# Pipeline prologue of the image-column turn, slot-index buffering for the row scatter, and ordering of the top-k index search

A Trainium2 kernel in raw Bass, reviewed for correctness before it was run.

## The reference

~~~python
import numpy as np
import jax
import jax.numpy as jnp
def _softmax(x, axis=-1):
    return jax.nn.softmax(x, axis=axis)
def _gelu(x):
    return jax.nn.gelu(x, approximate=True)
def _silu(x):
    return jax.nn.silu(x)
def _sigmoid(x):
    return jax.nn.sigmoid(x)
def _layernorm(x, axis=-1, eps=1e-05):
    m = jnp.mean(x, axis=axis, keepdims=True)
    v = jnp.var(x, axis=axis, keepdims=True)
    return (x - m) / jnp.sqrt(v + eps)
def _scatter_add(tgt, idx, src, axis=0):
    return tgt.at[idx].add(src)
def _segment_sum(src, seg, n):
    return jax.ops.segment_sum(src, seg, n)
kernel_name = 'mk_early_fusion_d1_tok_img512_r4_da2f59'
def setup_inputs(seed: int=0):
    np.random.seed(seed)
    _w = jnp.asarray
    def _rec_inputs():
        import jax
        import jax.numpy as jnp
        _rk = jax.random.key(seed)
        x = -0.000121822 + 0.999869 * jax.random.normal(jax.random.fold_in(_rk, 1), (128, 3, 196, 196), jnp.float32)
        txt = 0.322801 + 1.18033 * jax.random.normal(jax.random.fold_in(_rk, 2), (128, 128, 128), jnp.float32)
        return (x, txt)
    x, txt = _rec_inputs()
    def _L0_tok_setup():
        import jax, jax.numpy as jnp
        import numpy as np
        B, C, H, N_P, HID = (64, 3, 196, 14, 128)
        P = H // N_P
        IN_DIM = C * P * P
        SEQ = N_P * N_P + 1
        def sinusoidal_position(length, d):
            pos = jnp.arange(length, dtype=jnp.float32)[:, None]
            i = jnp.arange(d)[None, :]
            angle = pos / jnp.power(10000.0, (2 * (i // 2)).astype(jnp.float32) / d)
            return jnp.where(i % 2 == 0, jnp.sin(angle), jnp.cos(angle)).astype(jnp.float32)
        key = jax.random.key(seed)
        k_img, k_w, k_b, k_tok = jax.random.split(key, 4)
        img = jax.random.normal(k_img, (B, C, H, H), dtype=jnp.float32)
        W = jax.random.normal(k_w, (HID, IN_DIM), dtype=jnp.float32) / np.sqrt(IN_DIM)
        b = jax.random.normal(k_b, (HID,), dtype=jnp.float32) * 0.01
        token = jax.random.uniform(k_tok, (1, HID), dtype=jnp.float32)
        pos = sinusoidal_position(SEQ, HID)
        return {'img': img, 'W': W, 'b': b, 'token': token, 'pos': pos}
    _L0_tok_all = _L0_tok_setup()
    _L0_tok_in = {k: v for k, v in _L0_tok_all.items() if k in ('W', 'b', 'token', 'pos')}
    del _L0_tok_all
    def _L0_attn_setup():
        import jax, jax.numpy as jnp
        import numpy as np
        import math
        B, L, D = (2, 512, 128)
        N_SETS, PLANES = (4, 8)
        key = jax.random.key(seed)
        ks = jax.random.split(key, 10)
        s = 1.0 / math.sqrt(D)
        return {'x': jax.random.normal(ks[0], (B, L, D), jnp.float32), 'Wk': jax.random.normal(ks[1], (D, N_SETS * PLANES), jnp.float32) * s, 'bk': jnp.zeros((N_SETS * PLANES,), jnp.float32), 'Wq': jax.random.normal(ks[2], (D, N_SETS * PLANES), jnp.float32) * s, 'bq': jnp.zeros((N_SETS * PLANES,), jnp.float32), 'Wv': jax.random.normal(ks[3], (D, D), jnp.float32) * s, 'bv': jnp.zeros((D,), jnp.float32), 'set_weights': jax.random.normal(ks[4], (N_SETS,), jnp.float32), 'pos_freqs': jax.random.uniform(ks[5], (PLANES,), jnp.float32), 'Wg': jax.random.normal(ks[6], (D, D), jnp.float32) * s, 'bg': jnp.zeros((D,), jnp.float32), 'pos_weight': jax.random.normal(ks[7], (1,), jnp.float32), 'Wo': jax.random.normal(ks[8], (D, D), jnp.float32) * s, 'bo': jnp.zeros((D,), jnp.float32)}
    _L0_attn_all = _L0_attn_setup()
    _L0_attn_in = {k: v for k, v in _L0_attn_all.items() if k in ('Wk', 'bk', 'Wq', 'bq', 'Wv', 'bv', 'set_weights', 'pos_freqs', 'Wg', 'bg', 'pos_weight', 'Wo', 'bo')}
    del _L0_attn_all
    def _L0_ffn_setup():
        import jax, jax.numpy as jnp
        import numpy as np
        E = 64
        K = 2
        D = 128
        H = 64
        NSH = 2
        ROUTE_SCALE = 2.5
        CAP = 256
        STD = 0.02
        key = jax.random.key(seed)
        ks = jax.random.split(key, 8)
        x = jax.random.normal(ks[0], (4, 512, D), dtype=jnp.float32)
        gate_w = jax.random.normal(ks[1], (E, D), dtype=jnp.float32) * STD
        w1 = jax.random.normal(ks[2], (E, D, H), dtype=jnp.float32) * STD
        w3 = jax.random.normal(ks[3], (E, D, H), dtype=jnp.float32) * STD
        w2 = jax.random.normal(ks[4], (E, H, D), dtype=jnp.float32) * STD
        sw1 = jax.random.normal(ks[5], (D, H * NSH), dtype=jnp.float32) * STD
        sw3 = jax.random.normal(ks[6], (D, H * NSH), dtype=jnp.float32) * STD
        sw2 = jax.random.normal(ks[7], (H * NSH, D), dtype=jnp.float32) * STD
        return {'x': x, 'gate_w': gate_w, 'w1': w1, 'w3': w3, 'w2': w2, 'sw1': sw1, 'sw3': sw3, 'sw2': sw2}
    _L0_ffn_all = _L0_ffn_setup()
    _L0_ffn_in = {k: v for k, v in _L0_ffn_all.items() if k in ('gate_w', 'w1', 'w3', 'w2', 'sw1', 'sw3', 'sw2')}
    del _L0_ffn_all
    return {'x': x, 'txt': txt, 'L0_tok_W': _L0_tok_in['W'], 'L0_tok_b': _L0_tok_in['b'], 'L0_tok_token': _L0_tok_in['token'], 'L0_tok_pos': _L0_tok_in['pos'], 'L0_attn_Wk': _L0_attn_in['Wk'], 'L0_attn_bk': _L0_attn_in['bk'], 'L0_attn_Wq': _L0_attn_in['Wq'], 'L0_attn_bq': _L0_attn_in['bq'], 'L0_attn_Wv': _L0_attn_in['Wv'], 'L0_attn_bv': _L0_attn_in['bv'], 'L0_attn_set_weights': _L0_attn_in['set_weights'], 'L0_attn_pos_freqs': _L0_attn_in['pos_freqs'], 'L0_attn_Wg': _L0_attn_in['Wg'], 'L0_attn_bg': _L0_attn_in['bg'], 'L0_attn_pos_weight': _L0_attn_in['pos_weight'], 'L0_attn_Wo': _L0_attn_in['Wo'], 'L0_attn_bo': _L0_attn_in['bo'], 'L0_ffn_gate_w': _L0_ffn_in['gate_w'], 'L0_ffn_w1': _L0_ffn_in['w1'], 'L0_ffn_w3': _L0_ffn_in['w3'], 'L0_ffn_w2': _L0_ffn_in['w2'], 'L0_ffn_sw1': _L0_ffn_in['sw1'], 'L0_ffn_sw3': _L0_ffn_in['sw3'], 'L0_ffn_sw2': _L0_ffn_in['sw2']}
def reference(x, txt, L0_tok_W, L0_tok_b, L0_tok_token, L0_tok_pos, L0_attn_Wk, L0_attn_bk, L0_attn_Wq, L0_attn_bq, L0_attn_Wv, L0_attn_bv, L0_attn_set_weights, L0_attn_pos_freqs, L0_attn_Wg, L0_attn_bg, L0_attn_pos_weight, L0_attn_Wo, L0_attn_bo, L0_ffn_gate_w, L0_ffn_w1, L0_ffn_w3, L0_ffn_w2, L0_ffn_sw1, L0_ffn_sw3, L0_ffn_sw2):
    import jax
    import jax.numpy as jnp
    def _L0_tok_ref(img, W, b, token, pos):
        import jax, jax.numpy as jnp
        import numpy as np
        B, C, H, N_P, HID = (64, 3, 196, 14, 128)
        P = H // N_P
        IN_DIM = C * P * P
        SEQ = N_P * N_P + 1
        def sinusoidal_position(length, d):
            pos = jnp.arange(length, dtype=jnp.float32)[:, None]
            i = jnp.arange(d)[None, :]
            angle = pos / jnp.power(10000.0, (2 * (i // 2)).astype(jnp.float32) / d)
            return jnp.where(i % 2 == 0, jnp.sin(angle), jnp.cos(angle)).astype(jnp.float32)
        Bn = img.shape[0]
        patches = img.reshape(Bn, C, N_P, P, N_P, P)
        patches = patches.transpose(0, 2, 4, 1, 3, 5).reshape(Bn, N_P * N_P, IN_DIM)
        tokens = jnp.einsum('bsd,hd->bsh', patches, W) + b
        cls = jnp.broadcast_to(token[None, :, :], (Bn, 1, HID))
        out = jnp.concatenate([cls, tokens], axis=1) + pos
        return out
    def _L0_attn_ref(x, Wk, bk, Wq, bq, Wv, bv, set_weights, pos_freqs, Wg, bg, pos_weight, Wo, bo):
        import jax, jax.numpy as jnp
        import numpy as np
        import math
        B, L, D = (2, 512, 128)
        N_SETS, PLANES = (4, 8)
        Bx, Lx, Dx = x.shape
        pi = jnp.float32(math.pi)
        key_phase = jnp.tanh(x @ Wk + bk) * pi
        query_phase = jnp.tanh(x @ Wq + bq) * pi
        key_ph = jnp.exp(1j * key_phase.astype(jnp.complex64)).reshape(Bx, Lx, N_SETS, PLANES)
        qry_ph = jnp.exp(1j * query_phase.astype(jnp.complex64)).reshape(Bx, Lx, N_SETS, PLANES)
        V = (x @ Wv + bv).astype(jnp.complex64)
        weights = jax.nn.softmax(set_weights, axis=0)
        total = jnp.zeros((Bx, Lx, Dx), jnp.float32)
        for s in range(N_SETS):
            bound = key_ph[:, :, s, :, None] * V[:, :, None, :]
            memory = jnp.cumsum(bound, axis=1)
            retrieved = (memory * jnp.conj(qry_ph[:, :, s, :, None])).sum(axis=2).real
            total = total + weights[s] * retrieved
        pos = jnp.arange(Lx, dtype=jnp.float32)[:, None]
        pos_phase = pos * pos_freqs * (2.0 * pi)
        pos_ph = jnp.exp(1j * pos_phase.astype(jnp.complex64))
        bound_pos = pos_ph[None, :, :, None] * V[:, :, None, :]
        memory_pos = jnp.cumsum(bound_pos, axis=1)
        retrieved_pos = (memory_pos * jnp.conj(pos_ph)[None, :, :, None]).sum(axis=2).real
        gate = jax.nn.sigmoid(x @ Wg + bg)
        pos_contrib = jax.nn.sigmoid(pos_weight[0]) * retrieved_pos
        total = gate * total + (1.0 - gate) * pos_contrib
        positions = jnp.arange(1, Lx + 1, dtype=jnp.float32)
        norm = jnp.sqrt(positions * PLANES)[None, :, None]
        return x + total / norm @ Wo + bo
    def _L0_ffn_ref(x, gate_w, w1, w3, w2, sw1, sw3, sw2):
        import jax, jax.numpy as jnp
        import numpy as np
        E = 64
        K = 2
        D = 128
        H = 64
        NSH = 2
        ROUTE_SCALE = 2.5
        CAP = 256
        STD = 0.02
        bs, slen, d = x.shape
        xf = x.reshape(-1, d)
        logits = xf @ gate_w.T
        scores = jax.nn.sigmoid(logits.astype(jnp.float32))
        top_scores, top_idx = jax.lax.top_k(scores, K)
        top_scores = top_scores / (top_scores.sum(-1, keepdims=True) + 1e-20)
        top_scores = top_scores * ROUTE_SCALE
        flat_e = top_idx.reshape(-1)
        x_pairs = jnp.repeat(xf, K, axis=0)
        oh = jax.nn.one_hot(flat_e, E, dtype=jnp.int32)
        pos = jnp.take_along_axis(jnp.cumsum(oh, axis=0), flat_e[:, None], axis=1)[:, 0] - 1
        buf = jnp.zeros((E, CAP, d), dtype=xf.dtype).at[flat_e, pos].set(x_pairs, mode='drop')
        h = jax.nn.silu(jnp.einsum('ecd,edh->ech', buf, w1)) * jnp.einsum('ecd,edh->ech', buf, w3)
        y = jnp.einsum('ech,ehd->ecd', h, w2)
        valid = (pos < CAP)[:, None]
        y_pairs = jnp.where(valid, y[flat_e, jnp.minimum(pos, CAP - 1)], 0.0)
        routed = (y_pairs.reshape(-1, K, d) * top_scores[..., None].astype(xf.dtype)).sum(axis=1)
        shared = jax.nn.silu(xf @ sw1) * (xf @ sw3) @ sw2
        return (shared + routed).reshape(bs, slen, d)
    h = _L0_tok_ref(x, L0_tok_W, L0_tok_b, L0_tok_token, L0_tok_pos)
    h = jnp.concatenate([h, txt], axis=1)
    h = h + _L0_attn_ref(_layernorm(h, axis=-1), L0_attn_Wk, L0_attn_bk, L0_attn_Wq, L0_attn_bq, L0_attn_Wv, L0_attn_bv, L0_attn_set_weights, L0_attn_pos_freqs, L0_attn_Wg, L0_attn_bg, L0_attn_pos_weight, L0_attn_Wo, L0_attn_bo)
    h = h + _L0_ffn_ref(_layernorm(h, axis=-1), L0_ffn_gate_w, L0_ffn_w1, L0_ffn_w3, L0_ffn_w2, L0_ffn_sw1, L0_ffn_sw3, L0_ffn_sw2)
    return h
_drawn_inputs = setup_inputs
def setup_inputs(seed=0):
    import zlib
    import numpy as np
    out = dict(_drawn_inputs(seed))
    spreads = {'L0_attn_bk': (0.0, 0.1),
     'L0_attn_bq': (0.0, 0.298),
     'L0_attn_bv': (0.0, 0.1),
     'L0_attn_bg': (0.0, 0.8),
     'L0_attn_bo': (0.0, 0.1)}
    factors = {'L0_tok_b': 7.261,
     'L0_attn_pos_freqs': 8.0,
     'L0_ffn_gate_w': 8.0,
     'L0_ffn_w1': 8.0,
     'L0_ffn_w3': 8.0,
     'L0_ffn_w2': 8.0,
     'L0_ffn_sw1': 8.0,
     'L0_ffn_sw3': 8.0,
     'L0_ffn_sw2': 8.0}
    for name, (base, spread) in spreads.items():
        noise = np.random.default_rng([zlib.crc32(name.encode()), seed]).standard_normal(out[name].shape)
        drawn = base * np.exp(spread * noise) if base else spread * noise
        out[name] = jnp.asarray(drawn.astype(out[name].dtype))
    for name, factor in factors.items():
        out[name] = (out[name] * factor).astype(out[name].dtype)
    return out
~~~

## The kernel before

This version failed with a data race:

~~~text
RaceCondition: Single-core race (core 0)
READ(img) without proper synchronization with prior op WRITE(img) that updates s_xin1 to 112, but this READ only waited on s_xin1 >= 96. The prior op is SDMA packets on HWDGE queue of SP (qSPDynamicHW) engines 0,1,2,3,4,5,6,7,8,9,10,11,12,13 (#60 on engine 0).
Prior Instruction I-124 :  SP DMACopy wait:S[a_d2]>=2 out=[dt.float32@img_set+2744:[[12152, 14], [196, 14], [1, 196]]] in=[dt.float32@in_x_set+691488:[[196, 14], [2744, 14], [1, 196]]] queue=qSPDynamicHW mode=Copy oob_is_err=True cce_op=AluOpType.bypass single_packet=False ant_dge_precooked=True  update:S[s_xin1]+=16
Current Instruction I-1749 : ACT Activation wait:S[s_spread10]>=32 out=[dt.float32@img_set+6468:[[12152, 84], [1, 980]]] in=[dt.float32@img_set+2749:[[12152, 84], [1, 5], [14, 196]], 0, 1, 0] func=ActivationFunctionType.Copy  update:S[a_d1]++1
~~~

Parts that the change does not touch are left out, as marked.

~~~python
from contextlib import ExitStack
import numpy as np
import concourse.bass as bass
from concourse import mybir
F32 = mybir.dt.float32
BF16 = mybir.dt.bfloat16
I32 = mybir.dt.int32
U32 = mybir.dt.uint32
ALU = mybir.AluOpType
ACT = mybir.ActivationFunctionType
AX = mybir.AxisListType
B, C, H, G = 128, 3, 196, 14
P = H // G
D = 128
NIMG = G * G + 1
NTXT = 128
L = NIMG + NTXT
SETS, PLANES = 4, 8
HF = SETS * PLANES
E, TOPK, CAP, FH = 64, 2, 256, 64
PAIRS = B // 2
TILE = 128
TILES = [(0, TILE), (TILE, NIMG - TILE), (NIMG, NTXT)]
NT = len(TILES)
T1 = TILES[1][1]
CP = C * P
XW = G * H
PATCHES = G * G
CHUNKS = [(0, 5), (5, 5), (10, 4)]
COPIES = 3
SHIFT = 5
KROWS = COPIES * CP
W_COL, E_COL, P_COL, T_COL = D, D + 2, D + 4, D + 6
ROW = D + 7
SLOTS = E * CAP
TOKENS = B * L
SPARE = 4 * TILE
LN_EPS = 1e-5
ROUTE = 2.5
SIG_M1 = 1.0 / (1.0 + float(np.exp(1.0)))
PI_LOW = 3.1415925
TWO_PI = float(np.float32(2.0) * np.float32(np.pi))
# ... lines 43 to 45 left out
ROUND = 1.5 * 2.0**23
FAR = 1.0e6
CONST = {}
# ... lines 49 to 53 left out
CW = _at
# ... lines 55 to 82 left out
class Pair:
# ... lines 84 to 93 left out
    def runs(self):
        return self.j is not None or 0 <= self.c < PAIRS
    def count(self):
        return self.c + 1 if self.j is None else self.four + (self.c + 1)
# ... lines 98 to 104 left out
SKEW = 3
AHEAD = 3
HEAD = 8
# ... lines 108 to 119 left out
def wait(eng, sem, pair, back=0):
    q = pair.back(back)
    if q.j is not None or 0 <= q.c < PAIRS:
        eng.wait_ge(sem, q.count())
def wait_dma(eng, sems, pair, each, back=0):
    q = pair.back(back)
    if q.j is not None or q.c >= 0:
        n = len(sems)
        eng.wait_ge(sems[q.c % n], q.uses(n) * (16 * each))
# ... lines 129 to 152 left out
def wait_expert(eng, sem, pair, back=0, each=1):
    n = pair.number() + (1 - back)
    if not pair.fixed() or n > 0:
        eng.wait_ge(sem, n * each)
def is_first(pair):
# ... lines 158 to 160 left out
def program(nc, t, out, slots_d):
    ctx = ExitStack()
    with ctx:
        def sb(name, shape, dt=F32):
            return ctx.enter_context(nc.sbuf_tensor(name, shape, dt))
        def sem(name):
            return ctx.enter_context(nc.semaphore(name))
# ... lines 168 to 205 left out
        pw_col = sb("pw_col", [128, 1])
        neg_half = sb("neg_half", [128, 2 * NT])
        img = sb("img", [128, 2 * XW + XW + 2 * 2 * SHIFT * PATCHES])
        raw = img[0:2 * CP, 0:2 * XW].rearrange("p (u w) -> p u w", u=2)
        cols = img[0:2 * CP, 2 * XW:3 * XW].rearrange("p (b t) -> p b t", b=P)
        xk = img[0:KROWS, 3 * XW:].rearrange("p (u s m t) -> p u s m t", u=2, s=2, m=SHIFT)
        h_t = sb("h_t", [D, 2, 2 * TILE])
        h = sb("h", [128, 2, 2, NT, D])
        xh = sb("xh", [128, 2 * NT, D])
        st1 = sb("st1", [128, 2, 2 * NT, 6])
        ms1 = sb("ms1", [128, 2, 2 * NT])
        dm1 = sb("dm1", [128, 2 * NT])
        m21 = sb("m21", [128, 2 * NT])
        dd1 = sb("dd1", [128, 2 * NT])
        vs1 = sb("vs1", [128, 2 * NT])
        ve1 = sb("ve1", [128, 2, 2 * NT])
        rs1 = sb("rs1", [128, 2, 2 * NT])
        nb1 = sb("nb1", [128, 2, 2 * NT])
        hbo = sb("hbo", [128, 2, 2 * NT, D])
        x_t = sb("x_t", [D, 2, L])
        ph_t = sb("ph_t", [128, 2, L])
        ph_a = sb("ph_a", [128, 2, L])
        kq = sb("kq", [128, 2, 2, L])
        qn = sb("qn", [128, 2, L])
        v = sb("v", [128, 2, 2, NT, D])
        gt = sb("gt", [D, 2, L])
        a_t = sb("a_t", [128, 2, 2, L])
        gpos = sb("gpos", [D, 2, L])
        gsets = sb("gsets", [D, 2, L])
        tot = sb("tot", [D, 2, L])
        h2 = sb("h2", [128, 2, 2 * NT, D])
        st2 = sb("st2", [128, 2, 2 * NT, 6])
        ms2 = sb("ms2", [128, 2, 2 * NT])
        dm2 = sb("dm2", [128, 2 * NT])
        m22 = sb("m22", [128, 2 * NT])
        dd2 = sb("dd2", [128, 2 * NT])
        vs2 = sb("vs2", [128, 2 * NT])
        ve2 = sb("ve2", [128, 2, 2 * NT])
        rs2 = sb("rs2", [128, 2, 2 * NT])
        nb2 = sb("nb2", [128, 2, 2 * NT])
        xs = sb("xs", [128, 4, 2 * NT, ROW])
        x2_t = sb("x2_t", [D, 2, L])
        lg_t = sb("lg_t", [2 * E, L])
        lg = sb("lg", [128, 2 * NT, E])
        top = sb("top", [128, 2 * NT, 8])
        topi = sb("topi", [128, 2 * NT, 8], U32)
        hot = sb("hot", [128, 2, 2 * NT, E], BF16)
        both = sb("both", [128, 2 * NT + 1, E], BF16)
        cnt = sb("cnt", [128, 2 * NT, E], BF16)
        picked = sb("picked", [128, 2, 2 * NT, E], BF16)
        over = sb("over", [128, 2, 2 * NT])
        slotf = sb("slotf", [128, 2, 2 * NT])
        slot = sb("slot", [128, 2, 2, 2 * NT], I32)
        carry = sb("carry", [128, 2, E])
        lo = sb("lo", [128, 2 * NT, 2])
        hi = sb("hi", [128, 2 * NT, 2])
        slo = sb("slo", [128, 2 * NT, 2])
        thi = sb("thi", [128, 2 * NT, 2])
        rlo = sb("rlo", [128, 2 * NT, 2])
        sgl = sb("sgl", [128, 2 * NT, 2])
        sg = sb("sg", [128, 2 * NT, 2])
        ssum = sb("ssum", [128, 2 * NT])
        sinv = sb("sinv", [128, 2 * NT])
        sl = sb("sl", [D, 2, L])
        su = sb("su", [D, 2, L])
        fin = sb("fin", [128, 2, 2 * NT, D])
        flat_a = a_t[:, :, :, :].rearrange("p s a l -> p (s a l)")
        w_raw = flat_a[:, 0:CP * P].rearrange("p (a b) -> p a b", b=P)
        w_pad = flat_a[:, CP * P:CP * P + SHIFT * KROWS].rearrange("p (m k) -> p m k", k=KROWS)
        ph = kq[0:40, :, :, :].rearrange("p u s l -> p (u s) l")
        init_rows = sb("init_rows", [128, 8, ROW])
        flat_x = img
        at = [0]
        def part(*shape):
            n = int(np.prod(shape))
            a = flat_x[:, at[0]:at[0] + n]
            at[0] += n
            names = "abcd"[:len(shape)]
            return a.rearrange(f"p ({' '.join(names)}) -> p {' '.join(names)}", **dict(zip(names, shape)))
        spare = sb("spare", [128, 3])
        rows = part(4, 4, ROW)
        w13 = part(4, 2, 2 * FH)
        w2 = part(4, D)
        xe_t = part(2, 4 * TILE)
        ae = part(2, CAP)
        ge = part(2, CAP)
        ecur = sb("ecur", [128, 2, 4])
        esel = sb("esel", [128, 4])
        ewd = sb("ewd", [128, 4])
        ewm = sb("ewm", [128, 4])
        ew = sb("ew", [128, 2, 4])
        epd = sb("epd", [128, 2])
        esum = sb("esum", [128, 2])
        edif = sb("edif", [128, 2])
        epm = sb("epm", [128, 2])
        esame = sb("esame", [128, 2])
        eplace = sb("eplace", [128, 2])
        emate = sb("emate", [128, 2])
        ekept = sb("ekept", [128, 2])
        edump = sb("edump", [128, 2])
        emove = sb("emove", [128, 2])
        etokf = sb("etokf", [128, 2, 4])
        etok = sb("etok", [128, 4, 4], I32)
        ye = part(4, 4, D)
        mate = part(4, 2, CAP)
        ysum = part(4, 2, D)
        bank = ctx.enter_context(nc.psum_tensor("bank", [128, 8, 512], F32))
        s_const, s_wload, s_init, s_small = sem("s_const"), sem("s_wload"), sem("s_init"), sem("s_small")
# ... lines 314 to 320 left out
        names = """pe_tok pe_th pe_tx pe_k pe_q pe_v pe_g pe_sc pe_pf pe_pa pe_ta1 pe_ta pe_tx2 pe_f1 pe_lgt pe_f3 pe_lg pe_wo pe_o
            v_ht v_bnt v_st1 v_mm1 v_dd1 v_vs1 v_ve1 v_nb1 v_qn v_v v_ma v_mb v_w v_u v_tot v_hb v_hbo v_h2 v_st2 v_mm2 v_dd2
            v_vs2 v_ve2 v_nb2 v_su v_max v_lohi v_imax v_idx v_hot v_both v_cnt v_pick v_place v_over v_slot v_fin
            v_rlo v_sgl v_sg v_ssum v_sinv v_meta
            a_d0 a_d1 a_d2 a_h a_xh a_xt a_thk a_thq a_abs a_sin a_g a_x2 a_x2t a_lgt a_sl a_lg a_small
            p_rs1 p_rs2 p_go""".split()
        S = {n: sem(n) for n in names}
        enames = """e_tr e_xt e_z e_silu e_g e_y0 e_sel e_wd e_wm e_w e_cur e_spare e_yv e_comb e_sum
            e_rows e_prep e_psum e_same e_pm e_place e_mate e_mt e_kept e_move e_tok""".split()
        X = {n: sem(n) for n in enames}
# ... lines 331 to 333 left out
        N_W = 6
        N_SMALL = 4
        N_LATE = 8 + 4 + 6 + 3
# ... lines 337 to 339 left out
        def _(sp):
# ... lines 341 to 347 left out
            def late_loads():
# ... lines 349 to 359 left out
                sp.dma_start(bo_row[:, :], row("L0_attn_bo", D)).then_inc(s_late, 16)
            def empty_slots(part):
                sp.wait_ge(s_pre_p, 3)
                init_v = slots_d.rearrange("(n i p) r -> n p i r", p=128, i=8)
                for n in range(part * SLOTS // (128 * 8 * 2), (part + 1) * SLOTS // (128 * 8 * 2)):
                    sp.dma_start(init_v[n], init_rows[:, :, :]).then_inc(s_init, 16)
                if part == 1:
                    sp.dma_start(out[TOKENS:TOKENS + SPARE, :].rearrange("(i p) d -> p i d", p=128), init_rows[:, 0:4, 0:D])\
                        .then_inc(s_init, 16)
            def load(q):
                n = q.number()
                for i in range(2):
                    one = t["x"][bass.ds(n * 2 + i, 1)] if q.j is not None else t["x"][2 * q.c + i:2 * q.c + i + 1]
                    for c in range(C):
                        src = one[:, c].rearrange("o (g r) w -> r (o g) w", r=P)
                        dst = raw[i * CP + c * P:i * CP + (c + 1) * P, q.u, :].rearrange("r (g w) -> r g w", w=H)
                        sp.dma_start(dst, src).then_inc(s_xin[q.u], 16)
            def text(q):
# ... lines 378 to 380 left out
                n = q.number()
                txt = t["txt"][bass.ds(n * 2, 2)] if q.j is not None else t["txt"][2 * q.c:2 * q.c + 2]
                sp.dma_start(h[:, q.u, :, 2, :], txt.rearrange("s p d -> p s d")).then_inc(s_txt[q.u], 16)
            def spread(q, n):
# ... lines 385 to 389 left out
            def store(q):
                sp.wait_ge(S["v_fin"], q.count())
                n = q.number()
                o = out[bass.ds(n * (2 * L), 2 * L), :] if q.j is not None else out[q.c * 2 * L:(q.c + 1) * 2 * L, :]
                o = o.rearrange("(s l) d -> l s d", s=2)
                f = fin[:, q.u, :, :].rearrange("p (s t) d -> p t s d", s=2)
                for i, (t0, nt) in enumerate(TILES):
                    sp.dma_start(o[t0:t0 + nt], f[0:nt, i]).then_inc(s_store[q.u], 16)
            def body(k):
                if k.back(-1).runs():
# ... lines 400 to 406 left out
                    load(k.back(-3))
                if k.back(3).runs():
                    store(k.back(3))
                if k.back(-2).runs():
                    wait(sp, S["pe_tok"], k.back(-2), 2)
                    spread(k.back(-2), 0)
                    spread(k.back(-2), 2)
                if first(k.back(-2)):
                    late_loads()
                for part in range(2):
                    if first(k.back(part + 1)):
                        empty_slots(part)
            steps(sp, body, -AHEAD)
            for x in range(4):
                sp.wait_ge(s_scat[x], 16 * 4 * NT * (PAIRS // 4))
            for u in range(2):
                sp.wait_ge(s_store[u], 16 * NT * (PAIRS // 2))
            rows_v = slots_d.rearrange("(a q p) r -> a p q r", p=128, q=4)
            w13_v = [t[n].rearrange("(a e) d h -> a d e h", e=2) for n in ("L0_ffn_w1", "L0_ffn_w3")]
            w2_v = t["L0_ffn_w2"].rearrange("(a e) h d -> a (e h) d", e=2)
            def fetch(q):
                n, b = q.number(), q.load
                wait_expert(sp, X["e_y0"], q, 4)
                wait_expert(sp, X["e_prep"], q, 4)
                one = lambda v: (v[n:n + 1] if q.fixed() else v[bass.ds(n, 1)])
                sp.dma_start(rows[:, b, :, :], one(rows_v).rearrange("o p q r -> (o p) q r")).then_inc(e_load[b], 16)
                for i in range(2):
                    sp.dma_start(w13[:, b, i, :].rearrange("p (e h) -> p e h", e=2),
                                 one(w13_v[i]).rearrange("o d e h -> (o d) e h")).then_inc(e_load[b], 16)
                sp.dma_start(w2[:, b, :], one(w2_v).rearrange("o k d -> (o k) d")).then_inc(e_load[b], 16)
            expert_pairs(sp, fetch)
        @block.gpsimd
        def _(pool):
            g = nc.gpsimd
            g.memset(neg_half[:, :], -0.5)
            g.memset(freq[:, :], 0.0).then_inc(s_pre_p, 1)
            g.memset(init_rows[:, :, 0:E_COL], 0.0).then_inc(s_pre_p, 1)
            g.memset(init_rows[:, :, E_COL:P_COL], -1.0)
            g.memset(init_rows[:, :, P_COL:T_COL], 0.0)
            pool.wait_ge(s_const, 16)
            g.tensor_copy(init_rows[:, :, T_COL], cst("dump")).then_inc(s_pre_p, 1)
            pool.wait_ge(s_pre_p, 3)
            def rstd(ve, rs, q, s_ve, s_rs):
                wait(pool, s_ve, q)
                g.tensor_tensor(out=rs[:, q.u], in0=ve[:, q.u], in1=neg_half[:, :], op=ALU.pow).then_inc(s_rs, 1)
            def scatter(q, parts):
                for part in parts:
                    s, i = part // NT, part % NT
                    nt = TILES[i][1]
                    for r in range(TOPK):
                        g.indirect_dma_start(
                            out=slots_d, out_offset=bass.IndirectOffsetOnAxis(
                                ap=slot[0:nt, q.u, r, part:part + 1], axis=0),
                            in_=xs[0:nt, q.x, part, :], in_offset=None, bounds_check=SLOTS - 1,
                            oob_is_err=False).then_inc(s_scat[q.x], 16)
            def body(k):
                if k.back(2).runs():
                    rstd(ve2, rs2, k.back(2), S["v_ve2"], S["p_rs2"])
                if k.runs():
                    rstd(ve1, rs1, k, S["v_ve1"], S["p_rs1"])
                if k.back(4).runs():
                    scatter(k.back(4), (1, 2, 3, 4, 5))
                if k.back(3).runs():
                    wait(pool, S["v_slot"], k, 3)
                    wait(pool, S["v_meta"], k, 3)
                    if first(k.back(3)):
                        pool.wait_ge(s_init, 16 * (SLOTS // 1024 + 1))
                    wait(pool, S["p_go"], k, 4)
                    g.tensor_tensor(out=spare[:, 2:3], in0=neg_half[:, 0:1], in1=neg_half[:, 1:2], op=ALU.add)\
                        .then_inc(S["p_go"], 1)
                    scatter(k.back(3), (0,))
            steps(pool, body)
            for u in range(2):
                pool.wait_ge(s_store[u], 16 * NT * (PAIRS // 2))
            last_row = pool.to_reg(TOKENS + SPARE - 1)
            def add(q):
                wait_expert(pool, X["e_yv"], q)
                wait_expert(pool, X["e_spare"], q, 1)
                wait_expert(pool, e_add, q, 1, 64)
                g.tensor_tensor(out=spare[:, 0:1], in0=neg_half[:, 0:1], in1=neg_half[:, 1:2], op=ALU.add)\
                    .then_inc(X["e_spare"], 1)
                for m in range(4):
                    src = ysum[:, q.load, m, :] if m < 2 else ye[:, q.load, m, :]
                    g.indirect_dma_start(
                        out=out, out_offset=bass.IndirectOffsetOnAxis(ap=etok[:, q.load, m:m + 1], axis=0),
                        in_=src, in_offset=None, bounds_check=last_row,
                        compute_op=ALU.add).then_inc(e_add, 16)
            expert_pairs(pool, add)
            pool.wait_ge(e_add, (E // 2) * 64)
        @block.scalar
        def _(act):
            a = nc.scalar
            def turn_columns(q, n):
                b0, nb = CHUNKS[n]
                wait_dma(act, s_xin, q, 2 * C)
                wait_dma(act, s_spread[n], q, 2, 1)
                a.activation(cols[:, b0:b0 + nb, :],
                             raw[:, q.u, :].rearrange("p (t b) -> p b t", b=P)[:, b0:b0 + nb, :], ACT.Copy)\
                    .then_inc(S[f"a_d{n}"], 1)
            act.wait_ge(s_pre_p, 1)
            for i in range(2):
                act.dma_start(freq[i * 32:i * 32 + PLANES, :], colr("L0_attn_pos_freqs")).then_inc(s_small, 16)
            act.dma_start(setw[:, :], row("L0_attn_set_weights", SETS)).then_inc(s_small, 16)
            act.dma_start(pw_col[:, :], row("L0_attn_pos_weight", 1)).then_inc(s_small, 16)
            for c in range(2):
                for n in (0, 2, 1):
                    turn_columns(Pair(None, None, c), n)
            act.wait_ge(s_pre_v, 2)
            a.activation(setx[:, SETS:2 * SETS], setx[:, 0:SETS], ACT.Exp, accum_out=wcol[:, 1:2]).then_inc(s_pre_a, 1)
            a.activation(wcol[:, 2:3], pw_col[:, :], ACT.Exp, scale=-1.0).then_inc(s_pre_a, 1)
            act.wait_ge(s_pre_v, 3)
            a.activation(feat[0:PLANES, :], ph[0:PLANES, 1, :], ACT.Sin)
            a.activation(feat[32:40, :], ph[32:40, 1, :], ACT.Sin).then_inc(s_pre_a, 1)
            act.wait_ge(s_setup, 1)
            def image_rows(k):
                act.wait_ge(S["pe_th"], k.count())
                wait(act, S["v_hb"], k, 2)
                wait(act, S["v_st1"], k, 2)
                wait(act, S["a_xh"], k, 2)
                a.activation(h[:, k.u, :, 0:2, :], bank[:, 7, :].rearrange("p (s t d) -> p s t d", s=2, t=2),
                             ACT.Copy).then_inc(S["a_h"], 1)
            def normal_2(z):
                act.wait_ge(S["v_nb2"], z.count())
                wait_dma(act, s_scat, z, 4 * NT, 4)
                wait(act, S["pe_tx2"], z, 2)
                for i in range(2 * NT):
                    ins = a.activation(xs[:, z.x, i, 0:D], h2[:, z.u, i, :], ACT.Identity,
                                       bias=nb2[:, z.u, i:i + 1], scale=rs2[:, z.u, i:i + 1])
                ins.then_inc(S["a_x2"], 1)
            def columns_2(z):
                act.wait_ge(S["pe_tx2"], z.count())
                wait(act, S["pe_f3"], z, 1)
                a.activation(x2_t[:, :, :], bank[:, 0:2, 0:L], ACT.Copy).then_inc(S["a_x2t"], 1)
            def normal_1(k):
                act.wait_ge(S["v_nb1"], k.count())
                wait(act, S["pe_tx"], k, 1)
                wait(act, S["v_hb"], k, 1)
                for i in range(2 * NT):
                    ins = a.activation(xh[:, i, :], h[:, k.u, i // NT, i % NT, :], ACT.Identity,
                                       bias=nb1[:, k.u, i:i + 1], scale=rs1[:, k.u, i:i + 1])
                ins.then_inc(S["a_xh"], 1)
            def logit_columns(z):
                act.wait_ge(S["pe_lgt"], z.count())
                wait(act, S["pe_lg"], z, 1)
                a.activation(lg_t[:, :], bank[:, 1, 0:L], ACT.Copy).then_inc(S["a_lgt"], 1)
            def shared_silu(z):
                act.wait_ge(S["pe_f1"], z.count())
                wait(act, S["v_su"], z, 1)
                a.activation(sl[:, :, :], bank[:, 3:5, 0:L], ACT.Silu).then_inc(S["a_sl"], 1)
            def columns_1(k):
                act.wait_ge(S["pe_tx"], k.count())
                wait(act, S["pe_g"], k, 1)
                wait(act, S["pe_v"], k, 1)
                a.activation(x_t[:, :, :], bank[:, 1:3, 0:L], ACT.Copy).then_inc(S["a_xt"], 1)
            def logit_rows(z):
                act.wait_ge(S["pe_lg"], z.count())
                wait(act, S["v_imax"], z, 1)
                a.activation(lg[:, :, :].rearrange("p (s t) e -> p t s e", s=2),
# ... lines 565 to 635 left out
        def _(pe):
# ... lines 637 to 700 left out
            def counts(w):
# ... lines 702 to 706 left out
                for i in range(2 * NT):
                    nt = TILES[i % NT][1]
                    src = both[0:nt, i:i + 1, :].to_broadcast([nt, n - 1 - i, E])
                    ins = mm(bank[:, 3, (i + 1) * E:n * E], ones[0:nt, :], src, start=False, stop=(i == 2 * NT - 1))
                ins.then_inc(S["pe_pf"], 1)
            def position_out(y, s):
                for i, (t0, nt) in enumerate(TILES):
                    c0 = (0, L, L + L - TILE)[i]
                    ins = mm(bank[:, 2 + s, t0:L], v[0:nt, y.u, s, i, :], pos_a[0:nt, c0:c0 + L - t0],
                             start=(i == 0), stop=(i == NT - 1))
                return ins
# ... lines 718 to 724 left out
            def phase_out(y, s):
                for i, (t0, nt) in enumerate(TILES):
                    c0 = (0, L, L + L - TILE)[i]
                    ins = mm(bank[:, 5 + s, t0:L], v[0:nt, y.u, s, i, :],
                             a_t[0:nt, s].rearrange("p a l -> p (a l)")[:, c0:c0 + L - t0],
                             start=(i == 0), stop=(i == NT - 1))
                return ins
# ... lines 732 to 738 left out
            def transpose_2(z):
                pe.wait_ge(S["a_x2"], z.count())
                wait(pe, S["v_fin"], z, 1)
                for s in range(2):
                    for i, (t0, nt) in enumerate(TILES):
                        ins = tr(bank[:, s, t0:t0 + nt], xs[0:nt, z.x, s * NT + i, 0:D], ident[0:nt, 0:nt])
                ins.then_inc(S["pe_tx2"], 1)
            def shared_3b(z):
# ... lines 747 to 763 left out
            def transpose_1(k):
# ... lines 765 to 767 left out
                for s in range(2):
                    for i, (t0, nt) in enumerate(TILES):
                        ins = tr(bank[:, 1 + s, t0:t0 + nt], xh[0:nt, s * NT + i, :], ident[0:nt, 0:nt])
                ins.then_inc(S["pe_tx"], 1)
            def logit_rows(z):
# ... lines 773 to 876 left out
            def expert(q):
                if is_first(q):
                    turn(q)
                    hidden(q)
                if not is_last(q):
                    turn(q.next())
                if not is_first(q):
                    combine(q, 1)
                result(q)
                if not is_last(q):
                    hidden(q.next())
                else:
# ... lines 889 to 891 left out
        def _(dve):
            vv = nc.vector
            TS, TT, STT = vv.tensor_scalar, vv.tensor_tensor, vv.scalar_tensor_tensor
# ... lines 895 to 989 left out
            def one_hot(w):
                dve.wait_ge(S["v_idx"], w.count())
                wait(dve, S["v_pick"], w, 1)
                for r in range(2):
                    ins = TT(hot[:, r, :, :], cst("iota")[:, 0:E].rearrange("p (o e) -> p o e", o=1).to_broadcast([128, 2 * NT, E]),
                             xs[:, w.x, :, E_COL + r:E_COL + r + 1].to_broadcast([128, 2 * NT, E]), ALU.is_equal)
                ins.then_inc(S["v_hot"], 1)
            def either(w):
                dve.wait_ge(S["v_hot"], w.count())
                wait(dve, S["pe_pf"], w, 1)
                TT(both[:, 0:2 * NT, :], hot[:, 0, :, :], hot[:, 1, :, :], ALU.add).then_inc(S["v_both"], 1)
            def image_stats(k):
                dve.wait_ge(S["a_h"], k.count())
                for i in (0, 1, NT, NT + 1):
                    ins = vv.bn_stats(st1[:, k.u, i, :], h[:, k.u, i // NT, i % NT, :])
                ins.then_inc(S["v_st1"], 1)
            def add_shared(w):
                dve.wait_ge(S["pe_o"], w.count())
                wait_dma(dve, s_store, w, NT, 2)
                TT(fin[:, w.u].rearrange("p (s t) d -> p s (t d)", s=2), bank[:, 0:2, 0:NT * D],
                   h2[:, w.u].rearrange("p (s t) d -> p s (t d)", s=2), ALU.add).then_inc(S["v_fin"], 1)
            def mask(y, s, done, used):
                dve.wait_ge(S["pe_sc"], y.count())
                wait(dve, S[used], y, 1)
                TT(a_t[:, s, :, :], bank[:, 6 - 2 * s:8 - 2 * s, 0:L],
                   cst("mask").rearrange("p (a l) -> p a l", a=2), ALU.mult).then_inc(S[done], 1)
            def bias_scale(q, ms, rs, nb, s_rs, s_nb):
                wait(dve, s_rs, q)
                STT(nb[:, q.u, :], ms[:, q.u, :], -0.5, rs[:, q.u, :], ALU.mult, ALU.mult).then_inc(s_nb, 1)
            def running(w):
                dve.wait_ge(S["pe_pf"], w.count())
                prev, now = carry[:, 1 - w.u, :], carry[:, w.u, :]
                TT(cnt[:, :, :], bank[:, 3, 0:2 * NT * E].rearrange("p (t e) -> p t e", e=E),
                   prev.rearrange("p (o e) -> p o e", o=1).to_broadcast([128, 2 * NT, E]), ALU.add)
                TT(now, bank[:, 3, 2 * NT * E:(2 * NT + 1) * E], prev, ALU.add).then_inc(S["v_cnt"], 1)
            def pick(w):
                dve.wait_ge(S["v_cnt"], w.count())
                for r in range(2):
                    ins = TT(picked[:, r, :, :], hot[:, r, :, :], cnt[:, :, :], ALU.mult)
                ins.then_inc(S["v_pick"], 1)
            def places(w):
                dve.wait_ge(S["v_pick"], w.count())
                vv.reduce_sum(xs[:, w.x, :, P_COL:P_COL + 2].rearrange("p t r -> p r t"),
                              picked[:, :, :, :], AX.X).then_inc(S["v_place"], 1)
            def over_full(w):
                dve.wait_ge(S["v_place"], w.count())
                place = xs[:, w.x, :, P_COL:P_COL + 2].rearrange("p t r -> p r t")
                expert = xs[:, w.x, :, E_COL:E_COL + 2].rearrange("p t r -> p r t")
                TS(over[:, :, :], place, CAP - 0.5, FAR, ALU.is_gt, ALU.mult)
                STT(slotf[:, :, :], expert, float(CAP), place, ALU.mult, ALU.add).then_inc(S["v_over"], 1)
            def slots(w):
                dve.wait_ge(S["v_over"], w.count())
                TT(slot[:, w.u, :, :], slotf[:, :, :], over[:, :, :], ALU.add).then_inc(S["v_slot"], 1)
            def text_stats(q):
                wait_dma(dve, s_txt, q, 1)
                for i in (2, NT + 2):
                    ins = vv.bn_stats(st1[:, q.u, i, :], h[:, q.u, i // NT, i % NT, :])
                ins.then_inc(S["v_bnt"], 1)
            def weigh_position(y):
                dve.wait_ge(S["pe_pa"], y.count())
                dve.wait_ge(S["a_g"], y.count())
                STT(gpos[:, :, :], gt[:, :, :], -1.0, bank[:, 2:4, 0:L], ALU.add, ALU.mult).then_inc(S["v_w"], 1)
            def weigh_sets(y):
                dve.wait_ge(S["pe_ta"], y.count())
                STT(gsets[:, :, :], gt[:, :, :], 1.0, bank[:, 5:7, 0:L], ALU.add, ALU.mult).then_inc(S["v_u"], 1)
            def mix(y):
                dve.wait_ge(S["v_w"], y.count())
                dve.wait_ge(S["v_u"], y.count())
                wait(dve, S["pe_wo"], y, 1)
                TT(tot[:, :, :], gsets[:, :, :], gpos[:, :, :], ALU.subtract).then_inc(S["v_tot"], 1)
            def residual(k):
                dve.wait_ge(S["a_xh"], k.count())
                wait(dve, S["v_h2"], k, 2)
                TT(hbo[:, k.u], h[:, k.u].rearrange("p s t d -> p (s t) d"), xh[:, :, :], ALU.add).then_inc(S["v_hb"], 1)
            def residual_bias(k):
                dve.wait_ge(S["v_hb"], k.count())
                TT(hbo[:, k.u], hbo[:, k.u], bo_row[:, :].rearrange("p (o d) -> p o d", o=1).to_broadcast([128, 2 * NT, D]),
                   ALU.add).then_inc(S["v_hbo"], 1)
            def shared_product(z):
                dve.wait_ge(S["pe_f3"], z.count())
                dve.wait_ge(S["a_sl"], z.count())
                wait(dve, S["pe_o"], z, 1)
                TT(su[:, :, :], sl[:, :, :], bank[:, 6:8, 0:L], ALU.mult).then_inc(S["v_su"], 1)
            def top_values(z):
                dve.wait_ge(S["a_lg"], z.count())
                wait_dma(dve, s_scat, z, 4 * NT, 4)
                TS(xs[:, z.x, :, T_COL], xs[:, z.x, :, T_COL], 8.0 * L, None, ALU.add)
                for i in range(2 * NT):
                    ins = vv.max(top[:, i, :], lg[:, i, :])
                ins.then_inc(S["v_max"], 1)
            def second_rows(y):
                dve.wait_ge(S["pe_wo"], y.count())
                dve.wait_ge(S["v_hbo"], y.count())
                wait(dve, S["v_max"], y, 1)
                wait(dve, S["v_fin"], y, 2)
                wait(dve, S["a_x2"], y, 2)
                TT(h2[:, y.u].rearrange("p (s t) d -> p s (t d)", s=2), bank[:, 3:5, 0:NT * D],
                   hbo[:, y.u].rearrange("p (s t) d -> p s (t d)", s=2), ALU.add).then_inc(S["v_h2"], 1)
            def low_high(z):
                dve.wait_ge(S["v_max"], z.count())
                wait(dve, S["a_small"], z, 1)
                wait(dve, S["v_rlo"], z, 1)
                TS(lo[:, :, :], top[:, :, 0:2], -1.0, None, ALU.min)
                TS(hi[:, :, :], top[:, :, 0:2], -1.0, None, ALU.max).then_inc(S["v_lohi"], 1)
            def second_stats(y):
                dve.wait_ge(S["v_h2"], y.count())
                for i in range(2 * NT):
                    ins = vv.bn_stats(st2[:, y.u, i, :], h2[:, y.u, i, :])
                ins.then_inc(S["v_st2"], 1)
            def top_indices(z):
                for i in range(2 * NT):
                    ins = vv.max_index(topi[:, i, :], top[:, i, :], lg[:, i, :])
                ins.then_inc(S["v_imax"], 1)
            def score_reciprocal(z):
                dve.wait_ge(S["a_small"], z.count())
                vv.reciprocal(rlo[:, :, :], lo[:, :, :]).then_inc(S["v_rlo"], 1)
            def score_low(z):
                dve.wait_ge(S["v_rlo"], z.count())
                STT(sgl[:, :, :], rlo[:, :, :], 0.5 / SIG_M1, slo[:, :, :], ALU.mult, ALU.mult).then_inc(S["v_sgl"], 1)
            def score(z):
                dve.wait_ge(S["v_sgl"], z.count())
                STT(sg[:, :, :], thi[:, :, :], 1.0, sgl[:, :, :], ALU.add, ALU.mult).then_inc(S["v_sg"], 1)
            def score_sum(z):
                dve.wait_ge(S["v_sg"], z.count())
                STT(ssum[:, :], sg[:, :, 0], 1e-20, sg[:, :, 1], ALU.add, ALU.add).then_inc(S["v_ssum"], 1)
            def score_inverse(z):
                dve.wait_ge(S["v_ssum"], z.count())
                vv.reciprocal(sinv[:, :], ssum[:, :]).then_inc(S["v_sinv"], 1)
            def gate_weights(z):
                dve.wait_ge(S["v_sinv"], z.count())
                for r in range(2):
                    ins = STT(xs[:, z.x, :, W_COL + r], sg[:, :, r], ROUTE, sinv[:, :], ALU.mult, ALU.mult)
                ins.then_inc(S["v_meta"], 1)
            def value_rows(k):
                dve.wait_ge(S["pe_v"], k.count())
                wait(dve, S["pe_ta"], k, 2)
                wait(dve, S["pe_pa"], k, 2)
                TT(v[:, k.u], bank[:, 1:3, 0:NT * D].rearrange("p s (t d) -> p s t d", d=D),
                   bv_row[:, :].rearrange("p (a b d) -> p a b d", a=1, b=1).to_broadcast([128, 2, NT, D]), ALU.add)\
                    .then_inc(S["v_v"], 1)
            def body(k):
                y, z, w = k.back(1), k.back(2), k.back(3)
                if k.runs():
                    token_sum(k)
                if z.runs():
                    moments(z, "2")
                if y.runs():
                    scaled_query(y)
                if z.runs():
                    square(z, "2")
                if w.runs():
                    one_hot(w)
                if z.runs():
                    total(z, "2")
                    scaled(z, "2")
                if w.runs():
                    low_high(w)
                if k.runs():
                    image_stats(k)
                    moments(k, "1")
                if w.runs():
                    either(w)
                if k.runs():
# ... lines 1153 to 1264 left out
            def expert(q):
                if is_first(q):
                    prepare(q)
                    gated(q)
                if not is_last(q):
                    prepare(q.next())
                if not is_first(q):
                    finish(q, 1)
                if not is_last(q):
                    gated(q.next())
                weighted(q)
# ... lines 1276 to 1278 left out
_INS = ['x', 'txt', 'L0_tok_W', 'L0_tok_b', 'L0_tok_token', 'L0_tok_pos', 'L0_attn_Wk', 'L0_attn_bk', 'L0_attn_Wq',
# ... lines 1280 to 1282 left out
def build(nc, arrays):
    t = {n: nc.dram_tensor(f"in_{n}", a.shape, F32, kind="ExternalInput").ap() for n, a in arrays.items()}
    out = nc.dram_tensor("out_rows", (TOKENS + SPARE, D), F32, kind="ExternalOutput").ap()
    slots_d = nc.dram_tensor("slot_rows", (SLOTS, ROW), F32, kind="Internal").ap()
# ... lines 1287 to 1297 left out
~~~

## The change

The change completes a software pipeline in which the middle column chunk is turned one step later than the other two, and most of a pair's scatter is issued one step after its first part. The ScalarE prologue now turns all three chunks of pair 0 but only chunks 0 and 2 of pair 1, leaving chunk 1 to the steady-state body. The slot indices become four deep, like the `xs` rows they travel with, so a late scatter still finds its own indices. The index search waits for its maxima itself at the last pair, where the usual wait in `second_rows` is not issued.

~~~diff
--- before.py
+++ after.py
@@ -254,9 +254,9 @@
         cnt = sb("cnt", [128, 2 * NT, E], BF16)
         picked = sb("picked", [128, 2, 2 * NT, E], BF16)
         over = sb("over", [128, 2, 2 * NT])
         slotf = sb("slotf", [128, 2, 2 * NT])
-        slot = sb("slot", [128, 2, 2, 2 * NT], I32)
+        slot = sb("slot", [128, 4, 2, 2 * NT], I32)
         carry = sb("carry", [128, 2, E])
         lo = sb("lo", [128, 2 * NT, 2])
         hi = sb("hi", [128, 2 * NT, 2])
         slo = sb("slo", [128, 2 * NT, 2])
@@ -455,9 +455,9 @@
                     nt = TILES[i][1]
                     for r in range(TOPK):
                         g.indirect_dma_start(
                             out=slots_d, out_offset=bass.IndirectOffsetOnAxis(
-                                ap=slot[0:nt, q.u, r, part:part + 1], axis=0),
+                                ap=slot[0:nt, q.x, r, part:part + 1], axis=0),
                             in_=xs[0:nt, q.x, part, :], in_offset=None, bounds_check=SLOTS - 1,
                             oob_is_err=False).then_inc(s_scat[q.x], 16)
             def body(k):
                 if k.back(2).runs():
@@ -508,9 +508,9 @@
                 act.dma_start(freq[i * 32:i * 32 + PLANES, :], colr("L0_attn_pos_freqs")).then_inc(s_small, 16)
             act.dma_start(setw[:, :], row("L0_attn_set_weights", SETS)).then_inc(s_small, 16)
             act.dma_start(pw_col[:, :], row("L0_attn_pos_weight", 1)).then_inc(s_small, 16)
             for c in range(2):
-                for n in (0, 2, 1):
+                for n in (0, 2, 1)[0:3 - c]:
                     turn_columns(Pair(None, None, c), n)
             act.wait_ge(s_pre_v, 2)
             a.activation(setx[:, SETS:2 * SETS], setx[:, 0:SETS], ACT.Exp, accum_out=wcol[:, 1:2]).then_inc(s_pre_a, 1)
             a.activation(wcol[:, 2:3], pw_col[:, :], ACT.Exp, scale=-1.0).then_inc(s_pre_a, 1)
@@ -1038,9 +1038,9 @@
                 TS(over[:, :, :], place, CAP - 0.5, FAR, ALU.is_gt, ALU.mult)
                 STT(slotf[:, :, :], expert, float(CAP), place, ALU.mult, ALU.add).then_inc(S["v_over"], 1)
             def slots(w):
                 dve.wait_ge(S["v_over"], w.count())
-                TT(slot[:, w.u, :, :], slotf[:, :, :], over[:, :, :], ALU.add).then_inc(S["v_slot"], 1)
+                TT(slot[:, w.x, :, :], slotf[:, :, :], over[:, :, :], ALU.add).then_inc(S["v_slot"], 1)
             def text_stats(q):
                 wait_dma(dve, s_txt, q, 1)
                 for i in (2, NT + 2):
                     ins = vv.bn_stats(st1[:, q.u, i, :], h[:, q.u, i // NT, i % NT, :])
@@ -1096,8 +1096,10 @@
                 for i in range(2 * NT):
                     ins = vv.bn_stats(st2[:, y.u, i, :], h2[:, y.u, i, :])
                 ins.then_inc(S["v_st2"], 1)
             def top_indices(z):
+                if not z.back(-1).runs():
+                    dve.wait_ge(S["v_max"], z.count())
                 for i in range(2 * NT):
                     ins = vv.max_index(topi[:, i, :], top[:, i, :], lg[:, i, :])
                 ins.then_inc(S["v_imax"], 1)
             def score_reciprocal(z):
~~~

## The check

The check is the build for the chip, then a run in the instruction-level simulator with its race detector on. The run must end, and the outputs must be finite and agree with the reference within bounds. The ways it can end:

A. it passes
B. a data race: two accesses to the same memory (SBUF, PSUM or DRAM) that nothing orders, a PSUM bank conflict among them
C. a semaphore race: a wait that different increments can meet, or an increment or clear that is not ordered with a wait and can change what the wait sees
D. deadlock or hang: instructions wait on each other for ever, whether the build finds the cycle, the simulator stops, or the run times out
E. NaN or inf turns up in an output or on the way
F. wrong values: finite, but they differ from the reference by more than the check allows
G. a read of memory that was never written or still holds another tile's data, or an access out of bounds
H. the build refuses the kernel: no space, an operand or instruction that the hardware rules do not allow, or a check of the builder such as low-precision accumulation
I. the chip stops the program with an error

## The review, before the run

**Reported race, `raw`/`img`.** The failing read has input offset 2749 = 2744 + 5, so u=1 and chunk 1. Its wait `s_spread10>=32` identifies pair 1. The write is the first DMA of pair 3's load (96 + 16 = 112).

The SP body spreads chunks 0 and 2 for `k.back(-2)`. Chunk 1's spread can only lie in the hidden lines under `if k.back(-1).runs():`, ahead of `load(k.back(-3))`. The matching ScalarE body would turn chunk 1 of `k.back(-1)`, which is pair 1 at k=0. The old prologue had already turned it, so the body's read was a second one, after SP had legitimately refilled `raw`.

With `(0, 2, 1)[0:3 - c]`, c=0 gives (0,2,1) and c=1 gives (0,2). `a_d1` is then 1 after the prologue, 2 after body step 0 and 3 after step 1. SP's spread of pair 1 chunk 1 should need `a_d1>=2`, and load(3) follows it in SP order. This closes the race if the hidden body is as inferred.

**Start-up deadlock.** SP at k=0 now depends on ScalarE's body.
- Late loads are issued at SP k=-2, so setup does not depend on SP k=0.
- Pair 0's three chunks are spread by k=-1.
- Pair 1 chunk 1 needs `s_xin[1]>=96` and `s_spread[1][0]>=32`, both issued by SP at k=-1.

No cycle is visible, and step 0 now has the same form as later steps.

**`cols` and `xk`.** `wait_dma(act, s_spread[n], q, 2, 1)` protects each `cols` chunk from the previous pair's spread. For `xk`, `wait(sp, S["pe_tok"], k.back(-2), 2)` runs a step before the delayed chunk of the same pair. Safe.

**`slot`.** DVE writes it in `slots(w)`. SWDGE reads part 0 at Pool step w+3 and parts 1 to 5 at step w+4. With depth 4 the next writer is pair w+4. Earlier in DVE order, `top_values` for that pair runs `wait_dma(dve, s_scat, z, 4 * NT, 4)`. This waits for all 12 DMAs (192 counts) of pair w. The writer and the DMA offset both use `.x`. The Trainium skill's DMA page (DMA: Bandwidth & Descriptors) says only the full increment means all data has landed, and this wait asks for the full count. Each `s_scat[x]` belongs to one pair at a time.

**Scatter inputs.** Parts 1 to 5 carry no wait of their own, but Pool waited for that pair's `v_slot` and `v_meta` one step earlier. `xs` is protected by the same `s_scat` wait in `normal_2` and `top_values`.

**`top`.** `second_rows(y)` waits for `v_max` of y-1, which is z. At k=65, z=63 and y=64 does not run, so the added `dve.wait_ge(S["v_max"], z.count())` supplies the order. The Trainium skill's VectorE page (VectorE: DVE Perf Modes) says the DRAIN after every DVE op does not make a same-engine read after write safe. `low_high(w)` reads `top` early in step k, and `top_values(z)` is not called before it in the visible body. That write after read is on one engine, and what orders it is likely the wait for `a_small` in `score_reciprocal(w)`.

**Space and dtypes.** `slot` grows from 96 to 192 bytes per partition and stays int32. The listed tensors total roughly 150 KiB before the hidden constants. bf16 counts are exact to 256, and larger ones still exceed `CAP - 0.5`.

**Least trust.** The tail of `steps` is hidden. The last scatter needs `k.back(4)` = 63, so k=67, while `SKEW = 3` by itself suggests a last step of 66. If k=67 is missing, `s_scat[3]` ends 10 × 16 = 160 short and SP waits for ever. Every body call visible is guarded by `runs()` or `first()`, so an extra step is harmless, and the delayed scatter was evidently written with one in mind. The second doubt is another unsynchronised pair in the reordered DVE and ScalarE bodies, which the earlier run may not have reached.

Chances: A 0.56, B 0.19, C 0.04, D 0.11, E 0.01, F 0.05, G 0.02, H 0.01, I 0.01.

Forecast: A

## The result

The version passed the check. It also gave the right result on a Trainium2 chip.

## Why

**The reported race.** In the earlier failure the read starts at `img` offset 2749. `XW` is 14 × 196 = 2744, so this is `raw` with u = 1 from column 5, which is chunk 1. `S[s_spread10]>=32` fits `wait_dma(act, s_spread[n], q, 2, 1)` for pair 1. The write takes its source at 691488 = 6 × 115248, image 6, so it belongs to `load` of pair 3.

The diff changes no line of the SP block, and on ScalarE only the prologue. The new version gives right values, so chunk 1 of pair 1 is still turned, and that must happen in the unchanged ScalarE body. Before the change, then, it was turned twice: once in the prologue by `for n in (0, 2, 1)` and again in the body.

The SP waits did not change either, and the new run shows no race. So SP does order pair 3's load after the turn that makes `a_d1` equal to 2. Before, the prologue already made it 2, and the body's second read came after SP was free to refill `raw`. Now `(0, 2, 1)[0:3 - c]` leaves `a_d0`, `a_d1`, `a_d2` at 2, 1, 2 after the prologue, and the body's turn supplies the second `a_d1`. The SP line with that wait is left out above, so its form is inferred.

**`slot` at depth four.** Pool reads part 0 of pair w at step w+3 and the other five parts at w+4. With two buffers, DVE would rewrite them for pair w+2 at step w+5. This takes `slots` to run for `k.back(3)` and `top_values` for `k.back(2)`, since those calls are left out above. The latest `top_values` wait by then covers pair w-2, so no wait shown covers pair w.

With four, the next writer is pair w+4. Its own `wait_dma(dve, s_scat, z, 4 * NT, 4)` runs earlier on the same in-order engine. It asks for 12 × 16 = 192 counts per use of `s_scat[x]`, and `scatter` issues six parts times two ranks, which is 12 DMAs. Writer and DMA offset both use `.x`. Had one kept `.u`, pairs whose x differs from u would have read another pair's indices or unwritten ones (not run).

**`top` at the last pair.** `second_rows(y)` runs `wait(dve, S["v_max"], y, 1)`, which also covers `top_indices` of pair y-1 if it is issued first (the calls are left out above). For pair 63 no y follows. There `dve.wait_ge(S["v_max"], z.count())` supplies the wait between `vv.max` and `vv.max_index`.

**The tail.** The last late scatter belongs to pair 63 at k = 67. SP's final wait on `s_scat[3]` needs 16 × 12 × 16 = 3072. The run ended, so all those DMAs were issued.

**Not settled.** The earlier run stopped at the `img` race. No run shown has only part of the change, so nothing shows whether two-deep `slot` or the missing `v_max` wait would have been reported. Those two rest on the visible code and on the inferred order of the calls.

## On a chip

The version also ran right on a Trainium2 chip, but one run samples one timing. By the Trainium skill's page "DMA: Bandwidth & Descriptors", a DMA's engines finish independently and only the full semaphore increment means the data has landed; the full-count waits on `s_scat` and `s_xin` are among the waits that the code relies on for other timings.

## The review in hindsight

The forecast was right. The deciding step was reading the failing access by its numbers: "The failing read has input offset 2749 = 2744 + 5, so u=1 and chunk 1." It led to "the body's read was a second one, after SP had legitimately refilled `raw`". The unchanged body and the passing run bear that out.

The `slot` argument also stands, since it names the next writer, the earlier wait in its own engine's order, and the count of 192.

One small flaw is in the start-up check: "`s_xin[1]>=96` and `s_spread[1][0]>=32`, both issued by SP at k=-1." `steps(sp, body, -AHEAD)` starts at -3 and `load(k.back(-3))` serves pair 1 at k=-2, so the load is one step earlier than stated. This does not affect the conclusion. The place given least trust, the last step of `steps`, was a fair doubt; the run's end closes it.

## What to carry to other kernels

When a stage of a software pipeline moves by one step, recount its prologue: an item done both there and in the body raises its semaphore one too early, and a wait elsewhere that looks correct can then free the buffer before the second read. Recount the depth of every buffer that the moved stage reads, and find the wait that stands before its next writer. At the last trip, check for waits that were supplied by a following item that no longer runs.
